# A change to a kernel

A Trainium2 kernel in raw Bass. Each change is traced through the code before it is run; then its result is given, and at the end why.

## The inputs

From the reference program:

~~~python
kernel_name = 'mk_early_fusion_d1_tok_img1024_r4_e8c935'
~~~

The reference program's inputs, by name, type and shape:

~~~text
x: float32 [32, 3, 64, 64]
txt: float32 [32, 32, 256]
L0_tok_ln1_w: float32 [768]
L0_tok_W: float32 [256, 768]
L0_tok_ln2_w: float32 [256]
L0_attn_Wq: float32 [256, 256]
L0_attn_bq: float32 [256]
L0_attn_Wk: float32 [256, 256]
L0_attn_bk: float32 [256]
L0_attn_Wv: float32 [256, 256]
L0_attn_bv: float32 [256]
L0_attn_Wo: float32 [256, 256]
L0_attn_bo: float32 [256]
L0_attn_Wks: float32 [256]
L0_attn_bks: float32 []
L0_ffn_shared_w1: float32 [256, 1024]
L0_ffn_shared_b1: float32 [1024]
L0_ffn_shared_w2: float32 [1024, 256]
L0_ffn_shared_b2: float32 [256]
L0_ffn_router_w: float32 [256, 8]
L0_ffn_router_b: float32 [8]
L0_ffn_exp_w1: float32 [8, 256, 1024]
L0_ffn_exp_b1: float32 [8, 1024]
L0_ffn_exp_w2: float32 [8, 1024, 256]
L0_ffn_exp_b2: float32 [8, 256]
~~~

## The kernel

This version passes the check below. Parts that the changes do not touch are left out, as marked.

~~~python
from contextlib import ExitStack
import numpy as np
import concourse.bass as bass
from concourse import mybir
F32 = mybir.dt.float32
BF16 = mybir.dt.bfloat16
F32R = mybir.dt.float32r
I32 = mybir.dt.int32
U32 = mybir.dt.uint32
ALU = mybir.AluOpType
ACT = mybir.ActivationFunctionType
AX = mybir.AxisListType
P = 128
IMAGES, CHANNELS, SIDE, PATCH = 32, 3, 64, 16
GRID = SIDE // PATCH
IMG_TOK = GRID * GRID
TXT_TOK = 32
SEQ = IMG_TOK + TXT_TOK
D = 256
KD = D // P
PD = CHANNELS * PATCH * PATCH
KP = PD // P
HEADS, HS = 16, 16
# ... lines 24 to 28 left out
TOKENS = IMAGES * SEQ
TILES = TOKENS // P
ROUNDS = 4
# ... lines 32 to 38 stand in the diff
SORTED = FIRST + SLOT_TILES
ORDERS = EXPERTS + 2
RING = 2
W1_AT, W2_AT = 0, KD * FF
SPLIT = W2_AT + KF * D
PIECE = 1024
KPAD = 64
def reach(engine, sem, n):
    if not isinstance(n, int) or n > 0:
        engine.wait_ge(sem, n)
class Chain:
    def __init__(self, engine, sem):
        self.engine, self.sem, self.n, self.base = engine, sem, 0, 0
    def ends(self, ins):
        ins.then_inc(self.sem, 1)
        self.n += 1
    def settled(self):
        self.engine.wait_ge(self.sem, self.base + self.n)
    def loop(self, i, first, per_turn):
        self.base, self.n = first + i * per_turn, 0
    def leave(self, first, per_turn, turns):
        assert self.n == per_turn, (self.n, per_turn)
        self.base, self.n = 0, first + per_turn * turns
def program(nc, a, out):
    ctx = ExitStack()
    with ctx:
        def sb(name, shape, dt=F32):
            return ctx.enter_context(nc.sbuf_tensor(name, shape, dt))
# ... lines 67 to 70 left out
        own = dram("own", [TOKENS, D])
        rows = dram("rows", [SLOT_TILES * P, D])
# ... lines 73 to 79 stand in the diff
        ones = sb("ones", [P, P], BF16)
        numbers = sb("numbers", [P, 64])
        vcols = sb("vcols", [P, 12])
        ln2_w = sb("ln2_w", [P, D])
        bo = sb("bo", [P, D])
        rb = sb("rb", [P, EXPERTS])
        rw = sb("rw", [P, KD, EXPERTS])
        w_t = sb("w_t", [P, 4, KD, D])
        h = sb("h", [P, TILES, D])
        xf = sb("xf", [P, TILES, D])
        ring = sb("ring", [P, RING, 2 * SPLIT], F32R)
        b1s = sb("b1s", [P, RING, FF])
# ... lines 92 to 103 stand in the diff
        bn = sb("bn", [P, 8, 6])
        mv = sb("mv", [P, 4, 2])
        ve = sb("ve", [P, 4])
        rstd = sb("rstd", [P, 4])
# ... lines 108 to 125 left out
        base = sb("base", [P, EXPERTS])
# ... lines 127 to 132 left out
        need = sb("need", [1, ALL_TILES], I32)
        free_f = sb("free_f", [1, EXPERTS])
        free_i = sb("free_i", [1, 2, EXPERTS], I32)
        with ExitStack() as early:
# ... lines 137 to 154 stand in the diff
        h_lo = sb("h_lo", [P, KF, P], F32R)
        x_hi = sb("x_hi", [P, KD, P], F32R)
        x_lo = sb("x_lo", [P, KD, P], F32R)
        y = sb("y", [P, D])
        spare_hidden = [sb("h_hi_spare", [P, KF, P], F32R), sb("h_lo_spare", [P, KF, P], F32R)]
        yr = raw[:, 0:YR_BUFS * TOP * D].rearrange("p (b c d) -> p b c d", b=YR_BUFS, c=TOP)
        sm_tri = xf_t[:, 0, 0, :]
        S = {n: sem(n) for n in (
# ... lines 163 to 169 stand in the diff
            "wo_mm", "hb_ready", "h_new", "xf_ready", "xf_kept", "xf_tr", "xf_put", "rt_mm", "rt_read", "rt_lg", "rt_exp",
            "xf_stored", "rank_mm", "cnt_ready", "slots_ready", "scattered", "w1_ready", "w2_ready",
# ... lines 172 to 176 left out
        SIDE_BANK = {"T": (6, 7, 6), "W": (7, 6, 7), "Q": (6, 7), "X": (6, 7, 6), "R": (7,), "K": (6, 7), "V": (6, 7)}
        def xn_puts(i, n):
            return KD * ((R_TILES + 1) * i + (n + 1 if n else 0))
        GROUPS = ([0], [1, 2], [3, 4, 5, 6], [7, 8, 9, 10], [11])
# ... lines 181 to 192 stand in the diff
            return tuple(a[n][o - 1] for n in ("exp_w1", "exp_w2", "exp_b1", "exp_b2"))
        def tile_rows(dst, j):
            i, n = divmod(j, R_TILES)
            if n == 0:
                return dst[R_IMG * i:R_IMG * (i + 1), 0:IMG_TOK, :]
# ... lines 198 to 200 left out
        def _(sp):
            sp.dma_start(px[:, 0], a["patches"][0:P, :]).then_inc(S["px0_loaded"], 16)
            sp.dma_start(tw_t[:], a["tok_w"].rearrange("(k p) d -> p k d", p=P)).then_inc(S["tw_loaded"], 16)
            for i in range(1, ROUNDS):
                sp.dma_start(px[:, i], a["patches"][P * i:P * (i + 1), :]).then_inc(S["px_loaded"], 16)
            for n, name in enumerate(("wq", "wk", "wv", "wo")):
                sp.dma_start(w_t[:, n], a[name].rearrange("(k p) d -> p k d", p=P)).then_inc(S["w_loaded"], 16)
# ... lines 208 to 211 left out
            sp.dma_start(sm_tri, a["c_tri"]).then_inc(S["tri_loaded"], 16)
            own_v = own.rearrange("(t p) d -> p t d", p=P)
            def store_round(i):
# ... lines 215 to 220 stand in the diff
            def load(t, table, row, first=False):
                if not first:
                    sp.wait_ge(S["x_tr"], t)
                sp.dma_start(xs[:], table[bass.ds(row, 1)].rearrange("o p d -> (o p) d")).then_inc(S["xs_loaded"], 16)
# ... lines 225 to 231 stand in the diff
            store_round(ROUNDS - 2)
# ... lines 233 to 235 left out
            sp.wait_ge(S["xf_stored"], 16 * ROUNDS)
            with sp.Fori(3, FIRST) as t:
                load(t, own_t, t)
            sp.wait_ge(S["scattered"], 16 * TOP * TILES)
# ... lines 240 to 249 left out
            for n, j in enumerate(COMBINED):
                sp.wait_ge(S["combined"], n + 1)
                sp.dma_start(tile_rows(out, j), h[:, j, :]).then_inc(S["out_stored"], 16)
            sp.wait_ge(S["out_stored"], 16 * TILES)
        @block.gpsimd
        def _(pool):
            g = nc.gpsimd
            g.memset(xf_s[:, 0, :], 0.0).then_inc(S["zero_set"], 1)
            g.memset(half[:], -0.5).then_inc(S["pool_set"], 1)
            g.memset(one8[:], 1.0).then_inc(S["fill_set"], 1)
            g.memset(pr[:], 0.0).then_inc(S["pool_set"], 1)
            g.memset(xn_t[:, :, :, SEQ:], 0.0).then_inc(S["fill_set"], 1)
            g.memset(order_f[:], 0.0).then_inc(S["fill_set"], 1)
            W_DST = ((raw[:, W1_AT:W2_AT].rearrange("p (k f) -> p k f", k=KD), S["raw1_loaded"]),
                     (raw[:, W2_AT:SPLIT].rearrange("p (k d) -> p k d", k=KF), S["raw2_loaded"]))
            def load_raw(o, layer):
                dst, loaded = W_DST[layer]
                g.dma_start(dst, weights_of(o)[layer].rearrange("(k p) c -> p k c", p=P)).then_inc(loaded, 16)
            def load_bias(o, layer):
                dst, loaded = ((b1s, b1_loaded), (b2s, b2_loaded))[layer]
# ... lines 270 to 274 left out
            def high_part(dst, piece):
                g.tensor_scalar(dst(0), piece, 1.0, 0.0, ALU.mult, ALU.add).then_inc(S["w_hi"], 1)
            def low_part(dst, piece, n):
                pool.wait_ge(S["w_hi"], n + 1)
                g.tensor_tensor(dst(SPLIT), piece, dst(0).bitcast(F32), ALU.subtract).then_inc(S["w_lo"], 1)
            PIECES = SPLIT // PIECE
            def split_layer(o, layer):
                pool.wait_ge(W_DST[layer][1], 16 * (o + 1))
                for c in range(PIECES // 2 * layer, PIECES // 2 * (layer + 1)):
                    dst, piece = split_piece(o, c)
# ... lines 285 to 290 left out
            def inverse_root(n, k, ready="ve_ready", done="rstd_ready", first=0):
                pool.wait_ge(S[ready], k)
                g.tensor_tensor(rstd[:, first:n], ve[:, first:n], half[:, first:n], ALU.pow).then_inc(S[done], 1)
            def head_root(i):
# ... lines 295 to 302 stand in the diff
            for layer in range(2):
# ... lines 304 to 307 left out
            def head_bias(i):
                pool.wait_ge(S["xn_ready"], R_TILES * (i + 1))
                for n in range(R_TILES):
# ... lines 311 to 323 stand in the diff
                pool.wait_ge(S["xf_ready"], R_TILES * i + n + 1)
                g.tensor_copy(xf[:, R_TILES * i + n, :], xf_s[:, n, :]).then_inc(S["xf_kept"], 1)
            head_bias(0)
            for i in range(ROUNDS):
# ... lines 328 to 354 stand in the diff
            for layer in range(2):
                load_raw(1, layer)
            pool.wait_ge(S["zeroed"], 16)
# ... lines 358 to 389 left out
        def _(act):
            s = nc.scalar
# ... lines 392 to 401 stand in the diff
                          xf_s[:, 0, :].unsqueeze(1).broadcast_to([P, SLOT_TILES, D])).then_inc(S["zeroed"], 16)
            act.wait_ge(S["pool_set"], 2)
            s.activation(pad[0:1, 0:1], half[0:1, 0:1], ACT.Exp).then_inc(S["pad_set"], 1)
            act.wait_ge(S["fill_set"], 3)
            def xn_tile(i, n):
                act.wait_ge(S["xn_tr"], R_TILES * i + n + 1)
                src = ps[:, SIDE_BANK["T"][n], 0:KD * P].rearrange("p (k c) -> p k c", k=KD)
                for k in range(KD):
                    for g in ((0, 1), (0,), (1,))[n]:
                        toks, at_t = (IMG_TOK, 0) if n == 0 else (TXT_TOK, IMG_TOK)
                        c = 4 * toks * g if n == 0 else 0
# ... lines 413 to 418 stand in the diff
                             bias=vcols[:, 8 + k:9 + k]).then_inc(S["k_put"], 1)
            def values(i, n):
                act.wait_ge(S["v_mm"], 2 * i + n + 1)
# ... lines 422 to 435 stand in the diff
                    .then_inc(S["xf_put"], 1)
            def router_exp(i):
                act.wait_ge(S["rt_lg"], i + 1)
                s.activation(g_exp[:], g_lg[:], ACT.Exp).then_inc(S["rt_exp"], 1)
# ... lines 440 to 466 stand in the diff
                s.copy(x_hi[:].rearrange("p k c -> p (k c)"), ps[:, 5, 0:KD * P]).then_inc(S["x_high"], 1)
# ... lines 468 to 494 left out
        def _(dve):
# ... lines 496 to 502 left out
            def variance(first, last, parts):
                ch.settled()
                for i in range(first, last):
                    ch.ends(e.bn_aggr(mv[:, i, :], bn[:, parts * i:parts * (i + 1), :]))
                ch.settled()
# ... lines 508 to 514 stand in the diff
                    dve.wait_ge(S["pn_tr"], 2 * i + c + 1)
                    e.tensor_copy(pn_t[:, i, lo:hi].rearrange("p k c -> p (k c)"), ps[:, bank, 0:P * (hi - lo)])\
                        .then_inc(S["pn_put"], 1)
            def embed(first, last):
# ... lines 519 to 522 left out
                for i in range(first, last):
                    ch.ends(e.scalar_tensor_tensor(h[:, R_TILES * i, :], h[:, R_TILES * i, :], rstd[:, i:i + 1],
                                                   pos[:], ALU.mult, ALU.add))
            dve.wait_ge(S["px0_loaded"], 16)
            statistics(2, 0, pixels(0))
            variance(0, 1, 2)
# ... lines 529 to 534 stand in the diff
                    .then_inc(S["w_put"], 1)
# ... lines 536 to 543 left out
            dve.wait_ge(S["rstd_tok"], 2)
# ... lines 545 to 547 left out
            dve.wait_ge(S["c_loaded"], 16 * C_LOADS)
            dve.wait_ge(S["rstd_tok"], 3)
# ... lines 550 to 553 left out
            def spread(i, signal):
# ... lines 555 to 561 left out
                e.tensor_scalar(ve[:, 0:R_TILES], mv[:, 0:R_TILES, 1], EPS, None, ALU.add).then_inc(S[signal], 1)
            def normalise(i, dst, signal):
                for n in range(R_TILES):
                    e.tensor_scalar(dst[:, n, :], h[:, R_TILES * i + n, :], mv[:, n, 0:1], rstd[:, n:n + 1],
                                    ALU.subtract, ALU.mult).then_inc(S[signal], 1)
# ... lines 567 to 616 stand in the diff
                h_n = h[:, R_TILES * i + n, :]
                e.tensor_tensor(h_n, ps[:, SIDE_BANK["W"][n], 0:D], h_n, ALU.add).then_inc(S["h_new"], 1)
# ... lines 619 to 621 left out
            def tail_normalise(i):
                dve.wait_ge(S["zeroed"], 16)
                dve.wait_ge(S["rstd_tail"], i + 1)
                reach(dve, S["xf_kept"], R_TILES * i)
                normalise(i, xf_s, "xf_ready")
# ... lines 627 to 630 left out
            def router_logits(i):
                dve.wait_ge(S["rt_mm"], i + 1)
                e.tensor_tensor(g_lg[:], ps[:, SIDE_BANK["R"][0], 0:R_TILES * EXPERTS]
                                .rearrange("p (n e) -> p n e", e=EXPERTS),
                                rb[:].unsqueeze(1).broadcast_to(R8), ALU.add).then_inc(S["rt_read"], 1)
# ... lines 636 to 639 left out
            def choose(i):
# ... lines 641 to 655 left out
                for c in range(TOP):
                    e.tensor_tensor(pick[:, c, R_TILES * i:R_TILES * (i + 1), :],
                                    numbers[:, 43:43 + EXPERTS].unsqueeze(1).broadcast_to(R8),
                                    g_idf[:, :, c:c + 1].broadcast_to(R8), ALU.is_equal).then_inc(S["cnt_ready"], 1)
# ... lines 660 to 663 left out
            head_normalise(0)
            turned(3)
            dve.wait_ge(S["xn_tr"], R_TILES)
            for i in range(1, ROUNDS):
# ... lines 668 to 710 stand in the diff
                dve.wait_ge(S["cnt_ready"], TOP * ROUNDS)
                e.tensor_tensor(cnt[:], pick[:, 0], pick[:, 1], ALU.add).then_inc(S["cnt_ready"], 1)
# ... lines 713 to 738 left out
            def tables():
# ... lines 740 to 743 left out
                dve.wait_ge(S["fill_set"], 3)
# ... lines 745 to 765 left out
            def bias1(t, started=True):
                s_ = slot_of(t)
                for n in range(2):
# ... lines 769 to 771 left out
                    e.tensor_tensor(hp[:, 512 * n:512 * (n + 1)], ps[:, n, :],
                                    b1s[:, bass.ds(s_, 1), 512 * n:512 * (n + 1)]
                                    .rearrange("p o f -> p (o f)"), ALU.add).then_inc(S["hp_ready"], 1)
            def h_evac(t):
                for n in range(2):
                    dve.wait_ge(S["ht_hi"], 2 * t + n + 1)
                    hi, lo = hidden(t)
                    e.tensor_tensor(lo[:, 4 * n:4 * n + 4].rearrange("p k c -> p (k c)"), ps[:, 2 + n, :],
                                    hi[:, 4 * n:4 * n + 4].rearrange("p k c -> p (k c)").bitcast(F32),
                                    ALU.subtract).then_inc(S["ht_put"], 1)
            def bias2(t):
                s_ = slot_of(t)
                dve.wait_ge(S["l2"], t + 1)
                e.tensor_tensor(y[:], ps[:, 4, 0:D], b2s[:, bass.ds(s_, 1), :]
                                .rearrange("p o f -> p (o f)"), ALU.add).then_inc(S["y_ready"], 1)
# ... lines 787 to 847 left out
            def add_shared(t):
                h_j = h[:, t - SLOT_TILES, :]
                dve.wait_ge(S["l2"], t + 1)
                e.tensor_tensor(h_j, ps[:, y_bank(t), 0:D], h_j, ALU.add).then_inc(S["y_ready"], 1)
# ... lines 852 to 871 left out
        def _(pe):
            t_ = nc.tensor
            pe.wait_ge(S["c0_loaded"], 16 * 2)
            def embed(i):
# ... lines 876 to 882 stand in the diff
                    pe.wait_ge(S["w_put"], KP)
                pe.wait_ge(S["pn_put"], 2 * (i + 1))
                for k in range(KP):
                    last = t_.matmul(ps[:, 1 + i, 0:D], pn_t[:, i, k, :], tw_t[:, k, :], start=k == 0, stop=k == KP - 1)
                last.then_inc(S["tok_mm"], 1)
            def transpose_xn(i, n):
                if n == 2:
                    pe.wait_ge(S["xn_put"], xn_puts(i, 1))
                elif i:
                    pe.wait_ge(S["v_put"], 2 * i - 1 + n)
                else:
                    pe.wait_ge(S["pn_put"], 2 * (ROUNDS - 1))
                pe.wait_ge(S["xn_ready"], R_TILES * i + n + 1)
                for k in range(KD):
                    last = t_.transpose(ps[:, SIDE_BANK["T"][n], P * k:P * (k + 1)], xn[:, n, P * k:P * (k + 1)],
                                        ident[:])
                last.then_inc(S["xn_tr"], 1)
            def project(i, n):
                w, r = divmod(n, 2)
                pe.wait_ge(S["xn_put"], xn_puts(i, 3))
# ... lines 903 to 909 stand in the diff
                last.then_inc(S["proj"], 1)
            def make_values(i, n):
                if i < 2:
                    pe.wait_ge(S["k_put"], 2 * i + n + 1)
# ... lines 914 to 923 left out
            def output(i, n):
                if n == 2:
                    pe.wait_ge(S["h_new"], R_TILES * i + 1)
                elif i + 2 < ROUNDS:
                    pe.wait_ge(S["xn_put"], xn_puts(i + 2, 2 + n))
                elif i + 1 < ROUNDS:
                    pe.wait_ge(S["v_put"], 2 * (i + 1) + 2)
                elif n == 0:
                    pe.wait_ge(S["rt_read"], i)
                else:
                    pe.wait_ge(S["xf_put"], R_TILES * i)
                pe.wait_ge(S["o_put"], 8 * (i + 1))
                for k in range(KD):
                    last = t_.matmul(ps[:, SIDE_BANK["W"][n], 0:D], o_t[:, k, n, :], w_t[:, 3, k, :],
                                     start=k == 0, stop=k == KD - 1)
                last.then_inc(S["wo_mm"], 1)
            def transpose_xf(i, n):
                if i + 2 < ROUNDS and n < 2:
                    pe.wait_ge(S["k_put"], 2 * (i + 2) + n + 1)
                elif n == 2:
                    pe.wait_ge(S["xf_put"], R_TILES * i + 1)
                pe.wait_ge(S["xf_ready"], R_TILES * i + n + 1)
                for k in range(KD):
                    last = t_.transpose(ps[:, SIDE_BANK["X"][n], P * k:P * (k + 1)], xf_s[:, n, P * k:P * (k + 1)],
                                        ident[:])
                last.then_inc(S["xf_tr"], 1)
            def route(i):
                pe.wait_ge(S["xf_put"], R_TILES * (i + 1))
                for n in range(R_TILES):
                    for k in range(KD):
                        last = t_.matmul(ps[:, SIDE_BANK["R"][0], 8 * n:8 * n + 8], xf_t[:, n, k, :], rw[:, k, :],
# ... lines 955 to 1002 stand in the diff
            for n in range(R_TILES):
# ... lines 1004 to 1009 left out
            scores(0, 0)
            for i in range(ROUNDS):
                before, after = i > 0, i + 1 < ROUNDS
                for u in range(UNITS):
# ... lines 1014 to 1055 stand in the diff
                pe.wait_ge(S["tok_done"], 1)
                last = t_.matmul(ps[:, 6, 0:TILES * EXPERTS], tri[:], cnt[:].rearrange("p t e -> p (t e)"),
# ... lines 1058 to 1065 left out
            def x_transpose(t, first=False):
                pe.wait_ge(S["xs_loaded"], 16 * (t + 1))
                if first:
                    pe.wait_ge(S["o_put"], 8 * ROUNDS)
# ... lines 1070 to 1157 left out
def constants():
# ... lines 1159 to 1161 left out
    bias = np.where(k < q, f(0), np.where(k == q, times, f(-1e30))).astype(f)
    odd = ((np.arange(P) // HS) % 2).astype(f)
    parity = np.stack([1 - odd, odd, (1 - odd) * f(HS ** -0.5), odd * f(HS ** -0.5)], 1).astype(f)
# ... lines 1165 to 1173 left out
    return {"c_ident": np.eye(P, dtype=f), "c_bias": np.tile(bias, (2, 1)), "c_parity": parity, "c_numbers": numbers,
            "c_pos": np.tile(pe, (P // IMG_TOK, 1)),
# ... lines 1176 to 1200 left out
~~~

## The check

Each version is built for the chip and then run in the instruction-level simulator with its race detector on. The run must end, and the outputs must be finite and agree with the reference within bounds. A version can fail by a data race, a semaphore race, a deadlock, NaN or inf, wrong values, a read of memory that it has not written, or a refusal by the build. The simulator fills memory that was never written with NaN and refuses most reads of bytes that still belong to an earlier tile.

## Change 1, to the kernel above

~~~diff
--- before.py
+++ after.py
@@ -32,7 +32,14 @@
 R_IMG = IMAGES // ROUNDS
 R_TOK = R_IMG * SEQ
 R_TILES = R_TOK // P
-UNITS = 8
+UNITS = 4
+QUAD = 4
+THIRD = 16
+THIRDS = SEQ // THIRD
+HALF = P // HS
+WIDTHS = tuple(THIRD * (t + 1) for t in range(THIRDS))
+STARTS = tuple(QUAD * sum(WIDTHS[:t]) for t in range(THIRDS))
+ROW = QUAD * sum(WIDTHS)
 SLOT_TILES = TOP * TOKENS // P + EXPERTS - 1
 ALL_TILES = TILES + SLOT_TILES
 FIRST = 7
@@ -73,7 +80,7 @@
         ys = dram("ys", [SLOT_TILES * P, D])
         ps = ctx.enter_context(nc.psum_tensor("ps", [P, 8, 512], F32))
         ident = sb("ident", [P, P])
-        attn_bias = sb("attn_bias", [2 * SEQ, SEQ])
+        attn_bias = sb("attn_bias", [P, ROW])
         parity = sb("parity", [P, 4])
         pos = sb("pos", [P, D])
         tri = sb("tri", [P, P], BF16)
@@ -92,12 +99,15 @@
         b2s = sb("b2s", [P, RING, D])
         xn = sb("xn", [P, R_TILES, D])
         xn_t = sb("xn_t", [P, KD, R_IMG, KPAD])
-        lg = sb("lg", [2 * SEQ, 2, 8, SEQ])
-        pr = sb("pr", [2 * SEQ, 2, 8, KPAD])
-        mx = sb("mx", [2 * SEQ, 2, 8])
-        sm = sb("sm", [2 * SEQ, 2, 8])
-        rs = sb("rs", [2 * SEQ, 2, 8])
-        p_t = sb("p_t", [KPAD + SEQ, 2, 4 * 2 * SEQ])
+        qx = sb("qx", [P, KD, HALF, R_IMG, SEQ])
+        lg = sb("lg", [P, 2, ROW])
+        pr = sb("pr", [P, 2, THIRDS, QUAD, KPAD])
+        mx = sb("mx", [P, 2, THIRDS, QUAD])
+        sm = sb("sm", [P, 2, THIRDS, QUAD])
+        rs = sb("rs", [P, 2, THIRDS, QUAD])
+        p_t = sb("p_t", [KPAD + SEQ, 2, 2, THIRDS * P])
+        q_s = sb("q_s", [P, KD, R_TOK])
+        bq4 = sb("bq4", [P, KD])
         o_t = sb("o_t", [P, KD, R_TILES, P])
         xf_s = sb("xf_s", [P, R_TILES, D])
         xf_t = sb("xf_t", [P, R_TILES, KD, P])
@@ -137,18 +147,17 @@
             def sb_early(name, shape):
                 return early.enter_context(nc.sbuf_tensor(name, shape, F32))
             px = sb_early("px", [P, ROUNDS, PD])
-            pn = sb_early("pn", [P, ROUNDS, PD])
             pn_t = sb_early("pn_t", [P, ROUNDS, KP, P])
             tw_t = sb_early("tw_t", [P, KP, D])
+            bias3 = sb_early("bias3", [P, THIRDS, SEQ])
         xs = sb("xs", [P, D])
         raw = sb("raw", [P, SPLIT])
         with ExitStack() as middle:
             def sb_middle(name, shape):
                 return middle.enter_context(nc.sbuf_tensor(name, shape, F32))
-            qx = sb_middle("qx", [P, 2, KD, R_IMG, 2, SEQ])
             k_t = sb_middle("k_t", [P, 2, KD, R_TOK])
             v = sb_middle("v", [P, 2, R_IMG // 2, D])
-            o_odd = sb_middle("o_odd", [P, KD, 4 * SEQ])
+            o_odd = sb_middle("o_odd", [P, 2, QUAD * SEQ])
         hp = sb("hp", [P, FF])
         hg = sb("hg", [P, FF])
         h_hi = sb("h_hi", [P, KF, P], F32R)
@@ -163,7 +172,7 @@
             "c0_loaded", "c_loaded", "px0_loaded", "px_loaded", "tw_loaded", "tri_loaded", "w_loaded", "txt_loaded",
             "raw1_loaded", "raw2_loaded",
             "b1_0", "b1_1", "b2_0", "b2_1", "w_hi", "w_lo", "pad_set",
-            "zeroed", "zero_set", "fill_set", "vec_step", "pool_set", "ve_tok", "rstd_tok", "ve_tail", "rstd_tail",
+            "qx_zeroed", "bias3_loaded", "bias_set", "bq4_set", "q0_spread", "q1_spread", "zeroed", "zero_set", "fill_set", "vec_step", "pool_set", "ve_tok", "rstd_tok", "ve_tail", "rstd_tail",
             "w_put", "pn_ready", "pn_tr", "pn_put", "tok_mm", "tok_done",
             "ve_ready", "rstd_ready", "xn_ready", "xn_tr", "xn_put", "proj", "q_put", "k_put", "v_mm", "v_put",
             "scores", "logits", "shifted", "expd", "recip", "probs", "pr_tr", "pt_put", "av", "o_put",
@@ -181,12 +190,15 @@
         COMBINED = sum(GROUPS, [])
         assert sorted(COMBINED) == list(range(TILES))
         assert all(j <= FIRST + b for b, group in enumerate(GROUPS) for j in group)
+        def third(buf, n, t):
+            return buf[:, n % 2, STARTS[t]:STARTS[t] + QUAD * WIDTHS[t]].rearrange("p (b k) -> p b k", b=QUAD)
         def hidden(t):
             return spare_hidden if isinstance(t, int) and t == ALL_TILES - 2 else (h_hi, h_lo)
         def y_bank(t):
             return 5 if isinstance(t, int) and t == ALL_TILES - 1 else 4
         block = ctx.enter_context(nc.Block())
-        C_LOADS = 8
+        C_LOADS = 7
+        q_spread = [S["q0_spread"], S["q1_spread"]]
         def weights_of(o):
             if o in (0, ORDERS - 1):
                 return a["shared_w1"], a["shared_w2"], a["shared_b1"], a["shared_b2"]
@@ -215,6 +227,17 @@
                 sp.wait_ge(S["xf_kept"], R_TILES * (i + 1))
                 sp.dma_start(own_v[:, R_TILES * i:R_TILES * (i + 1), :], xf[:, R_TILES * i:R_TILES * (i + 1), :])\
                     .then_inc(S["xf_stored"], 16)
+            def spread_queries(i):
+                for k in range(KD):
+                    sp.wait_ge(S["q_put"], KD * i + k + 1)
+                    if i == 0:
+                        sp.wait_ge(S["qx_zeroed"], 1)
+                    else:
+                        sp.wait_ge(S["scores"], UNITS * (i - 1) + 2 * (k + 1))
+                    for j in range(HALF):
+                        rows_j = slice(HS * j, HS * (j + 1))
+                        sp.dma_start(qx[rows_j, k, j].rearrange("p b q -> p (b q)"), q_s[rows_j, k, :])\
+                            .then_inc(q_spread[k], 16)
             ys_v = ys.rearrange("(t p) d -> t p d", p=P)
             rows_t = rows.rearrange("(t p) d -> t p d", p=P)
             own_t = own.rearrange("(t p) d -> t p d", p=P)
@@ -225,7 +248,10 @@
             def store(n):
                 sp.wait_ge(S["y_ready"], FIRST + n + 1)
                 sp.dma_start(ys_v[bass.ds(n, 1)].rearrange("o p d -> (o p) d"), y[:]).then_inc(S["y_stored"], 16)
+            for i in range(ROUNDS - 1):
+                spread_queries(i)
             store_round(0)
+            spread_queries(ROUNDS - 1)
             store_round(1)
             sp.wait_ge(S["xf_stored"], 16 * 2)
             load(0, own_t, 0, first=True)
@@ -295,8 +321,13 @@
                 inverse_root(R_TILES, 1 + i)
             pool.wait_ge(S["pool_set"], 2)
             inverse_root(1, 1, "ve_tok", "rstd_tok")
+            g.memset(qx[:], 0.0).then_inc(S["qx_zeroed"], 1)
             inverse_root(4, 2, "ve_tok", "rstd_tok", first=1)
             inverse_root(1, 3, "ve_tok", "rstd_tok")
+            pool.wait_ge(S["bias3_loaded"], 16 * HALF)
+            for t, (at, w) in enumerate(zip(STARTS, WIDTHS)):
+                g.tensor_copy(attn_bias[:, at:at + QUAD * w].rearrange("p (b k) -> p b k", k=w),
+                              bias3[:, t:t + 1, 0:w].broadcast_to([P, QUAD, w])).then_inc(S["bias_set"], 1)
             head_root(0)
             inverse_root(4, 4, "ve_tok", "rstd_tok", first=1)
             pool.wait_ge(S["tok_done"], 1)
@@ -311,13 +342,12 @@
                     h_n = h[:, R_TILES * i + n, :]
                     g.tensor_tensor(h_n, h_n, bo[:], ALU.add).then_inc(S["hb_ready"], 1)
             def multiply(n):
-                if n < 0:
-                    return
                 pool.wait_ge(S["recip"], n + 1)
-                reach(pool, S["pr_tr"], n - 1)
-                g.tensor_tensor(pr[:, n % 2, :, 0:SEQ], lg[:, n % 2],
-                                rs[:, n % 2].unsqueeze(2).broadcast_to([2 * SEQ, 8, SEQ]), ALU.mult)\
-                    .then_inc(S["probs"], 1)
+                reach(pool, S["pr_tr"], 2 * (n - 1))
+                for t, w in enumerate(WIDTHS):
+                    g.tensor_tensor(pr[:, n % 2, t, :, 0:w], third(lg, n, t),
+                                    rs[:, n % 2, t].unsqueeze(2).broadcast_to([P, QUAD, w]), ALU.mult)\
+                        .then_inc(S["probs"], 1)
             def tail_root(i):
                 inverse_root(R_TILES, i + 1, "ve_tail", "rstd_tail")
             def keep(i, n):
@@ -328,27 +358,26 @@
                 before, after = i > 0, i + 1 < ROUNDS
                 dst, piece = split_piece(0, i)
                 for u in range(UNITS):
-                    multiply(UNITS * i + u - 1)
+                    multiply(UNITS * i + u)
                     if after and u == 0:
                         head_root(i + 1)
                     if after and u == 1:
                         head_bias(i + 1)
-                    if u == 3:
+                    if u == 1:
                         if i == 0:
                             for layer in range(2):
                                 pool.wait_ge(W_DST[layer][1], 16)
                         high_part(dst, piece)
-                    if u == 4:
-                        low_part(dst, piece, i)
-                    if before and u == 5:
+                    if before and u == 2:
                         tail_root(i - 1)
-                    if before and u == 7:
+                    if before and u == 3:
                         for n in range(R_TILES):
                             keep(i - 1, n)
+                    if u == 3:
+                        low_part(dst, piece, i)
             pool.wait_ge(S["w_lo"], PIECES)
             for layer in range(2):
                 tell_weights(0, layer)
-            multiply(UNITS * ROUNDS - 1)
             tail_root(ROUNDS - 1)
             for n in range(R_TILES):
                 keep(ROUNDS - 1, n)
@@ -392,10 +421,13 @@
             for dst, src in ((ident, a["c_ident"]), (vcols, a["vcols"])):
                 act.dma_start(dst[:], src).then_inc(S["c0_loaded"], 16)
             for dst, src in ((numbers, a["c_numbers"]),
-                             (parity, a["c_parity"]), (pos, a["c_pos"]), (attn_bias, a["c_bias"]),
+                             (parity, a["c_parity"]), (pos, a["c_pos"]),
                              (ln2_w, a["ln2_w"].partition_broadcast(P)), (bo, a["bo"].partition_broadcast(P)),
                              (rb, a["rb"].partition_broadcast(P)), (rw, a["rw"].rearrange("(k p) e -> p k e", p=P))):
                 act.dma_start(dst[:], src).then_inc(S["c_loaded"], 16)
+            for j in range(HALF):
+                act.dma_start(bias3[HS * j:HS * (j + 1)],
+                              a["c_bias"][0:SEQ].rearrange("(t q) k -> q t k", q=THIRD)).then_inc(S["bias3_loaded"], 16)
             act.wait_ge(S["zero_set"], 1)
             act.wait_ge(S["txt_loaded"], 16 * ROUNDS)
             act.dma_start(rows.rearrange("(t p) d -> p t d", p=P)[:],
@@ -413,6 +445,14 @@
                         s.copy(xn_t[:, k, 4 * g:4 * g + 4, at_t:at_t + toks].rearrange("p (a c) t -> p c a t", a=2),
                                src[:, k, c:c + 4 * toks].rearrange("p (c a t) -> p c a t", c=2, a=2))\
                             .then_inc(S["xn_put"], 1)
+            def queries(i, k):
+                if i == 0:
+                    act.wait_ge(S["bq4_set"], 1)
+                else:
+                    act.wait_ge(q_spread[k], 16 * HALF * i)
+                act.wait_ge(S["proj"], 4 * i + k + 1)
+                s.activation(q_s[:, k, :], ps[:, SIDE_BANK["Q"][k], 0:R_TOK], ACT.Identity,
+                             bias=bq4[:, k:k + 1], scale=HS ** -0.5).then_inc(S["q_put"], 1)
             def keys(i, k):
                 act.wait_ge(S["proj"], 4 * i + 2 + k + 1)
                 s.activation(k_t[:, i % 2, k, :], ps[:, SIDE_BANK["K"][k], 0:R_TOK], ACT.Identity,
@@ -422,14 +462,13 @@
                 s.copy(v[:, i % 2, 2 * n:2 * n + 2, :].rearrange("p b c -> p (b c)"), ps[:, SIDE_BANK["V"][n], :])\
                     .then_inc(S["v_put"], 1)
             def exps(n):
-                act.wait_ge(S["shifted"], n + 1)
+                act.wait_ge(S["shifted"], THIRDS * (n + 1))
                 s.activation(lg[:, n % 2], lg[:, n % 2], ACT.Exp).then_inc(S["expd"], 1)
             def put(n):
-                if n < 0:
-                    return
-                act.wait_ge(S["pr_tr"], n + 1)
                 reach(act, S["av"], n - 1)
-                s.copy(p_t[:, n % 2, :], ps[0:KPAD + SEQ, 2 + n % 2, 0:8 * SEQ]).then_inc(S["pt_put"], 1)
+                for c in range(2):
+                    act.wait_ge(S["pr_tr"], 2 * n + c + 1)
+                    s.copy(p_t[:, n % 2, c, :], ps[0:KPAD + SEQ, 2 + c, 0:THIRDS * P]).then_inc(S["pt_put"], 1)
             def ffn_input(i, n):
                 act.wait_ge(S["xf_tr"], R_TILES * i + n + 1)
                 s.copy(xf_t[:, n].rearrange("p k c -> p (k c)"), ps[:, SIDE_BANK["X"][n], 0:KD * P])\
@@ -440,27 +479,38 @@
             for n in range(R_TILES):
                 xn_tile(0, n)
             for k in range(KD):
+                queries(0, k)
+            for k in range(KD):
                 keys(0, k)
+            exps(0)
             for i in range(ROUNDS):
                 before, after = i > 0, i + 1 < ROUNDS
                 for u in range(UNITS):
-                    put(UNITS * i + u - 2)
-                    exps(UNITS * i + u)
-                    if u == 1:
-                        if i > 1:
-                            router_exp(i - 2)
+                    n = UNITS * i + u
+                    if u == 0:
                         values(i, 0)
                         values(i, 1)
-                    if after and u in (2, 3):
-                        for n in ((0, 1), (2,))[u - 2]:
-                            xn_tile(i + 1, n)
-                    if after and u in (6, 7):
-                        keys(i + 1, u - 6)
-                    if before and u == 7:
-                        for n in range(R_TILES):
-                            ffn_input(i - 1, n)
-            put(UNITS * ROUNDS - 2)
-            put(UNITS * ROUNDS - 1)
+                    if i > 1 and u == 1:
+                        router_exp(i - 2)
+                    if after and u == 1:
+                        xn_tile(i + 1, 0)
+                        xn_tile(i + 1, 1)
+                    if u < 3:
+                        exps(n + 1)
+                    if after and u == 3:
+                        keys(i + 1, 0)
+                    put(n)
+                    if after and u == 1:
+                        xn_tile(i + 1, 2)
+                    if after and u == 2:
+                        queries(i + 1, 0)
+                        queries(i + 1, 1)
+                    if after and u == 3:
+                        keys(i + 1, 1)
+                        exps(n + 1)
+                    if before and u == 3:
+                        for m in range(R_TILES):
+                            ffn_input(i - 1, m)
             router_exp(ROUNDS - 2)
             def x_evac(t):
                 act.wait_ge(S["x_tr"], t + 1)
@@ -508,7 +558,7 @@
                 e.tensor_scalar(ve[:, first:last], mv[:, first:last, 1], EPS, None, ALU.add)\
                     .then_inc(S["ve_tok"], 1)
             def scale_patches(i):
-                e.tensor_scalar(pn[:, i, :], px[:, i, :], mv[:, i, 0:1], rstd[:, i:i + 1], ALU.subtract, ALU.mult)\
+                e.tensor_scalar(px[:, i, :], px[:, i, :], mv[:, i, 0:1], rstd[:, i:i + 1], ALU.subtract, ALU.mult)\
                     .then_inc(S["pn_ready"], 1)
             def turned(i):
                 for c, (bank, lo, hi) in enumerate(((7, 0, 4), (0, 4, KP))):
@@ -529,6 +579,7 @@
             dve.wait_ge(S["rstd_tok"], 1)
             scale_patches(0)
             dve.wait_ge(S["c0_loaded"], 16 * 2)
+            e.tensor_scalar(bq4[:], vcols[:, KP:KP + KD], HS ** -0.5, None, ALU.mult).then_inc(S["bq4_set"], 1)
             dve.wait_ge(S["tw_loaded"], 16)
             for k in range(KP):
                 e.tensor_scalar(tw_t[:, k, :], tw_t[:, k, :], vcols[:, k:k + 1], None, ALU.mult)\
@@ -567,50 +618,46 @@
             def head_normalise(i):
                 dve.wait_ge(S["rstd_ready"], 1 + i)
                 normalise(i, xn, "xn_ready")
-            def queries(i, k):
-                dve.wait_ge(S["proj"], 4 * i + k + 1)
-                for par in range(2):
-                    e.tensor_scalar(qx[:, i % 2, k, :, par, :],
-                                    ps[:, SIDE_BANK["Q"][k], 0:R_TOK].rearrange("p (b q) -> p b q", q=SEQ),
-                                    vcols[:, 6 + k:7 + k], parity[:, 2 + par:3 + par], ALU.add, ALU.mult)\
-                        .then_inc(S["q_put"], 1)
             def shift(n):
                 b = n % 2
-                reach(dve, S["probs"], n - 1)
+                reach(dve, S["probs"], THIRDS * (n - 1))
                 dve.wait_ge(S["scores"], n + 1)
-                e.tensor_tensor(lg[:, b], ps[0:2 * SEQ, b, 0:8 * SEQ].rearrange("p (n k) -> p n k", k=SEQ),
-                                attn_bias[:].unsqueeze(1).broadcast_to([2 * SEQ, 8, SEQ]), ALU.add)\
-                    .then_inc(S["logits"], 1)
+                e.tensor_tensor(lg[:, b], ps[:, b, 0:ROW], attn_bias[:], ALU.add).then_inc(S["logits"], 1)
                 dve.wait_ge(S["logits"], n + 1)
-                ch.ends(e.reduce_max(mx[:, b], lg[:, b], AX.X))
-                ch.settled()
-                e.tensor_tensor(lg[:, b], lg[:, b], mx[:, b].unsqueeze(2).broadcast_to([2 * SEQ, 8, SEQ]),
-                                ALU.subtract).then_inc(S["shifted"], 1)
+                for t in range(THIRDS):
+                    ch.ends(e.reduce_max(mx[:, b, t], third(lg, n, t), AX.X))
+                ch.settled()
+                for t, w in enumerate(WIDTHS):
+                    e.tensor_tensor(third(lg, n, t), third(lg, n, t),
+                                    mx[:, b, t].unsqueeze(2).broadcast_to([P, QUAD, w]), ALU.subtract)\
+                        .then_inc(S["shifted"], 1)
             def denominators(n):
+                b = n % 2
+                dve.wait_ge(S["expd"], n + 1)
+                for t in range(THIRDS):
+                    ch.ends(e.reduce_sum(sm[:, b, t], third(lg, n, t), AX.X))
+                ch.settled()
+                e.reciprocal(rs[:, b], sm[:, b]).then_inc(S["recip"], 1)
+            def select(n):
                 if n < 0:
                     return
-                b = n % 2
-                dve.wait_ge(S["expd"], n + 1)
-                ch.ends(e.reduce_sum(sm[:, b], lg[:, b], AX.X))
-                ch.settled()
-                e.reciprocal(rs[:, b], sm[:, b]).then_inc(S["recip"], 1)
-            def select(i, g):
-                dve.wait_ge(S["av"], UNITS * i + 4 * g + 4)
+                i, u = divmod(n, UNITS)
+                k, g = divmod(u, 2)
+                dve.wait_ge(S["av"], n + 1)
                 reach(dve, S["wo_mm"], R_TILES * i)
-                for k in range(KD):
-                    o2 = ps[:, 4:6, :].rearrange("p c (a x) -> p (c a) x", a=2)[:, :, 2 * SEQ * k:2 * SEQ * (k + 1)]\
-                        .rearrange("p b (a q) -> p b a q", a=2)
-                    odd = o_odd[:, k].rearrange("p (b q) -> p b q", b=4)
-                    reach(dve, S["o_put"], 8 * i + 4 * g + 2 * k - 2)
-                    ch.ends(e.tensor_scalar(odd, o2[:, :, 1, :],
-                                            parity[:, 1:2], vcols[:, 10 + k:11 + k], ALU.mult, ALU.add))
-                    ch.settled()
-                    for dst, at_q, n_q in (
-                            (o_t[:, k, 0, 4 * IMG_TOK * g:4 * IMG_TOK * (g + 1)], 0, IMG_TOK),
-                            (o_t[:, k, 1 + g, :], IMG_TOK, TXT_TOK)):
-                        e.scalar_tensor_tensor(
-                            dst.rearrange("p (b q) -> p b q", b=4), o2[:, :, 0, at_q:at_q + n_q], parity[:, 0:1],
-                            odd[:, :, at_q:at_q + n_q], ALU.mult, ALU.add).then_inc(S["o_put"], 1)
+                o2 = ps[:, 4:6, :].rearrange("p e (a x) -> p (e a) x", a=2)[:, :, 0:2 * SEQ]\
+                    .rearrange("p b (a q) -> p b a q", a=2)
+                odd = o_odd[:, n % 2].rearrange("p (b q) -> p b q", b=QUAD)
+                reach(dve, S["o_put"], 2 * (n - 1))
+                ch.ends(e.tensor_scalar(odd, o2[:, :, 1, :], parity[:, 1:2], vcols[:, 10 + k:11 + k],
+                                        ALU.mult, ALU.add))
+                ch.settled()
+                for dst, at_q, n_q in (
+                        (o_t[:, k, 0, 4 * IMG_TOK * g:4 * IMG_TOK * (g + 1)], 0, IMG_TOK),
+                        (o_t[:, k, 1 + g, :], IMG_TOK, TXT_TOK)):
+                    e.scalar_tensor_tensor(
+                        dst.rearrange("p (b q) -> p b q", b=QUAD), o2[:, :, 0, at_q:at_q + n_q], parity[:, 0:1],
+                        odd[:, :, at_q:at_q + n_q], ALU.mult, ALU.add).then_inc(S["o_put"], 1)
             def residual(i, n):
                 dve.wait_ge(S["hb_ready"], R_TILES * (i + 1))
                 dve.wait_ge(S["wo_mm"], R_TILES * i + n + 1)
@@ -668,43 +715,40 @@
                 dve.wait_ge(S["tok_mm"], i + 1)
                 statistics(1, i, [ps[:, 1 + i, 0:D]])
             variance(1, ROUNDS, 1)
-            queries(0, 0)
             dve.wait_ge(S["tri_loaded"], 16)
             ch.ends(e.tensor_copy(tri[:], sm_tri))
             dve.wait_ge(S["rstd_tok"], 4)
             embed(1, ROUNDS)
             ch.settled()
             e.memset(ones[:], 1.0).then_inc(S["tok_done"], 1)
-            queries(0, 1)
+            dve.wait_ge(S["bias_set"], THIRDS)
+            shift(0)
             for i in range(ROUNDS):
                 before, after = i > 0, i + 1 < ROUNDS
                 for u in range(UNITS):
-                    if u == 6:
-                        select(i, 0)
-                    shift(UNITS * i + u)
-                    denominators(UNITS * i + u - 1)
+                    n = UNITS * i + u
+                    if after and u == 1:
+                        head_normalise(i + 1)
+                    denominators(n)
+                    if before and u == 2:
+                        residual(i - 1, 1)
+                    select(n - 1)
+                    if before and u == 3:
+                        tail_normalise(i - 1)
+                    if n + 1 < UNITS * ROUNDS:
+                        shift(n + 1)
                     if after and u == 0:
                         spread(i + 1, "ve_ready")
                     if i > 1 and u == 0:
                         router_logits(i - 2)
-                    if after and u == 1:
-                        head_normalise(i + 1)
                     if i > 1 and u == 1:
                         choose(i - 2)
+                    if before and u == 1:
+                        residual(i - 1, 0)
                     if before and u == 2:
-                        select(i - 1, 1)
-                    if before and u == 4:
-                        residual(i - 1, 0)
-                        residual(i - 1, 1)
-                    if before and u == 5:
                         residual(i - 1, 2)
                         tail_spread(i - 1)
-                    if after and u in (5, 6):
-                        queries(i + 1, u - 5)
-                    if before and u == 6:
-                        tail_normalise(i - 1)
-            denominators(UNITS * ROUNDS - 1)
-            select(ROUNDS - 1, 1)
+            select(UNITS * ROUNDS - 1)
             router_logits(ROUNDS - 2)
             choose(ROUNDS - 2)
             def count():
@@ -876,7 +920,7 @@
                 pe.wait_ge(S["pn_ready"], i + 1)
                 for bank, lo, hi in ((7, 0, 4), (0, 4, KP)):
                     for k in range(lo, hi):
-                        last = t_.transpose(ps[:, bank, P * (k - lo):P * (k - lo + 1)], pn[:, i, P * k:P * (k + 1)],
+                        last = t_.transpose(ps[:, bank, P * (k - lo):P * (k - lo + 1)], px[:, i, P * k:P * (k + 1)],
                                             ident[:])
                     last.then_inc(S["pn_tr"], 1)
                 if i == 0:
@@ -903,7 +947,7 @@
                 if w == 0:
                     reach(pe, S["h_new"], R_TILES * (i - 2) + 2 + r)
                 else:
-                    pe.wait_ge(S["q_put"], 4 * i + 2 * (r + 1))
+                    pe.wait_ge(S["q_put"], KD * i + r + 1)
                 for k in range(KD):
                     last = t_.matmul(ps[:, SIDE_BANK["QK"[w]][r], 0:R_TOK], w_t[:, w, k, P * r:P * (r + 1)],
                                      xn_t[:, k, :, 0:SEQ], start=k == 0, stop=k == KD - 1)
@@ -955,48 +999,43 @@
                                          start=k == 0, stop=k == KD - 1)
                 last.then_inc(S["rt_mm"], 1)
             def scores(i, u):
-                g, r = divmod(u, 4)
-                if u == 0:
-                    pe.wait_ge(S["q_put"], 4 * (i + 1))
-                    pe.wait_ge(S["k_put"], 2 * (i + 1))
-                reach(pe, S["logits"], UNITS * i + u - 1)
-                for b in range(4):
-                    for k in range(KD):
-                        c, at_b = SEQ * (4 * g + b), SEQ * block_of(b, k)
-                        last = t_.matmul(ps[0:2 * SEQ, u % 2, at_b:at_b + SEQ],
-                                         qx[32 * r:32 * (r + 1), i % 2, k, 4 * g + b].rearrange("p a q -> p (a q)"),
-                                         k_t[32 * r:32 * (r + 1), i % 2, k, c:c + SEQ], start=True, stop=True)
+                k, g = divmod(u, 2)
+                n = UNITS * i + u
+                if g == 0:
+                    pe.wait_ge(q_spread[k], 16 * HALF * (i + 1))
+                    pe.wait_ge(S["k_put"], KD * i + k + 1)
+                reach(pe, S["logits"], n - 1)
+                for t, (at, w) in enumerate(zip(STARTS, WIDTHS)):
+                    for b in range(QUAD):
+                        c = QUAD * g + b
+                        last = t_.matmul(ps[:, n % 2, at + w * b:at + w * (b + 1)],
+                                         qx[:, k, :, c, THIRD * t:THIRD * (t + 1)],
+                                         k_t[:, i % 2, k, SEQ * c:SEQ * c + w], start=True, stop=True)
                 last.then_inc(S["scores"], 1)
-            def block_of(b, k):
-                return 4 * (b // 2) + 2 * k + b % 2
             def transpose_probs(n):
-                if n < 0:
-                    return
-                b2 = n % 2
-                pe.wait_ge(S["probs"], n + 1)
-                reach(pe, S["pt_put"], n - 1)
-                for c in range(4):
-                    last = t_.transpose(ps[0:KPAD + SEQ, 2 + b2, 2 * SEQ * c:2 * SEQ * (c + 1)],
-                                        pr[:, b2, 2 * c:2 * c + 2, :].rearrange("p n k -> p (n k)")
-                                        [:, 0:KPAD + SEQ], ident[0:2 * SEQ, 0:2 * SEQ])
-                last.then_inc(S["pr_tr"], 1)
+                pe.wait_ge(S["probs"], THIRDS * (n + 1))
+                for c in range(2):
+                    reach(pe, S["pt_put"], 2 * (n - 1) + c + 1)
+                    for t in range(THIRDS):
+                        last = t_.transpose(ps[0:KPAD + SEQ, 2 + c, P * t:P * (t + 1)],
+                                            pr[:, n % 2, t, 2 * c:2 * c + 2, :].rearrange("p b k -> p (b k)")
+                                            [:, 0:KPAD + SEQ], ident[:])
+                    last.then_inc(S["pr_tr"], 1)
             def attend(n):
-                if n < 0:
-                    return
                 i, u = divmod(n, UNITS)
-                g, r = divmod(u, 4)
-                pe.wait_ge(S["pt_put"], UNITS * i + u + 1)
+                k, g = divmod(u, 2)
+                pe.wait_ge(S["pt_put"], 2 * (n + 1))
                 if u == 0:
                     pe.wait_ge(S["v_put"], 2 * (i + 1))
-                if r == 0:
-                    reach(pe, S["o_put"], 8 * i + 4 * g)
-                for b in range(4):
-                    for k in range(KD):
-                        keys, c = slice(KPAD * (b % 2), KPAD * (b % 2) + SEQ), 2 * (b // 2) + k
-                        at_b = 256 * (b // 2) + 2 * SEQ * k
-                        last = t_.matmul(ps[32 * r:32 * (r + 1), 4 + b % 2, at_b:at_b + 2 * SEQ],
-                                         v[keys, i % 2, 2 * g + b // 2, P * k + 32 * r:P * k + 32 * (r + 1)],
-                                         p_t[keys, u % 2, 2 * SEQ * c:2 * SEQ * (c + 1)], start=True, stop=True)
+                reach(pe, S["o_put"], 2 * n)
+                for c in range(2):
+                    for r in range(4):
+                        for b in range(2):
+                            keys = slice(KPAD * b, KPAD * b + SEQ)
+                            last = t_.matmul(ps[32 * r:32 * (r + 1), 4 + b, 256 * c:256 * c + 2 * SEQ],
+                                             v[keys, i % 2, 2 * g + c, P * k + 32 * r:P * k + 32 * (r + 1)],
+                                             p_t[keys, n % 2, c, :].rearrange("p (t j q) -> p j t q", t=THIRDS, j=HALF)
+                                             [:, 2 * r:2 * r + 2], start=True, stop=True)
                 last.then_inc(S["av"], 1)
             for i in range(ROUNDS - 1):
                 embed(i)
@@ -1014,42 +1053,37 @@
                     n = UNITS * i + u
                     if u + 1 < UNITS:
                         scores(i, u + 1)
-                    if after and u == 3:
-                        transpose_xn(i + 1, 2)
-                    if before and u == 4:
-                        output(i - 1, 1)
-                    if after and u == 5:
-                        project(i + 1, 1)
-                    if after and u == 6:
-                        project(i + 1, 2)
-                    if before and u == 7:
-                        transpose_xf(i - 1, 0)
-                    transpose_probs(n - 1)
-                    attend(n - 2)
-                    if u == 1:
+                    if u == 0:
                         make_values(i, 0)
                         make_values(i, 1)
-                    if after and u == 2:
+                    if after and u == 1:
                         transpose_xn(i + 1, 0)
                         transpose_xn(i + 1, 1)
-                    if before and u == 3:
+                    if before and u == 2:
+                        output(i - 1, 2)
+                    if after and u == 3:
+                        project(i + 1, 2)
+                    transpose_probs(n)
+                    if after and u == 1:
+                        transpose_xn(i + 1, 2)
+                    if before and u == 1:
                         output(i - 1, 0)
-                    if before and u == 4:
-                        output(i - 1, 2)
-                    if after and u == 4:
+                    if after and u == 2:
                         project(i + 1, 0)
-                    if after and u == 6:
+                    if after and u == 3:
                         project(i + 1, 3)
+                    attend(n)
+                    if before and u == 1:
+                        output(i - 1, 1)
+                    if after and u == 2:
+                        project(i + 1, 1)
                 if after:
                     scores(i + 1, 0)
                 if before:
-                    transpose_xf(i - 1, 1)
-                    transpose_xf(i - 1, 2)
+                    for n in range(R_TILES):
+                        transpose_xf(i - 1, n)
                     if after:
                         route(i - 1)
-            transpose_probs(UNITS * ROUNDS - 1)
-            attend(UNITS * ROUNDS - 2)
-            attend(UNITS * ROUNDS - 1)
             route(ROUNDS - 2)
             def rank():
                 pe.wait_ge(S["cnt_ready"], TOP * ROUNDS + 1)
~~~

### Trace

1. Hunks in order.
 - Constants: UNITS 8 to 4. QUAD=4, THIRDS=3, HALF=8, WIDTHS=(16,32,48), STARTS=(0,64,192), ROW=384.
 - Buffers: `attn_bias`, `lg`, `pr`, `mx`, `sm`, `rs` and `p_t` are reshaped. `qx` becomes permanent; `q_s` and `bq4` are new. `pn` is removed, and `bias3` joins the early stack.
 - Semaphores: `qx_zeroed`, `bias3_loaded`, `bias_set`, `bq4_set`, `q0_spread` and `q1_spread` are new. C_LOADS becomes 7.
 - SP: `spread_queries` does DMAs q_s to qx.
 - Pool: memset of qx, copies to `attn_bias`, three multiplies per unit, new loop placement.
 - ACT: seven fewer-plus-new loads, `queries`, `exps` and `put` on new counts, new loop.
 - DVE: in-place `px`, `bq4`, new `shift`, `denominators` and per-unit `select`, new loop.
 - PE: transposes read `px`, `scores` use banks 0/1, probabilities use banks 2/3, `attend` uses banks 4/5, new loop order with side banks 6/7.

2. Early stack against its reuse, in bytes per partition. px 0..12288, pn_t ..24576, tw_t ..30720, bias3 ..31296. Over it: xs 1024, raw 16384 to 17408, k_t 6144 to 23552, v 8192 to 31744. Does `v` overwrite `bias3` before Pool has copied it? Slot 0 of v ends at 27648, so only slot 1 touches it. Slot 1 is written in round 1, after `dve.wait_ge(S["bias_set"], THIRDS)` and the whole chain behind `shift(0)`. No collision.

3. Constant loads: the ACT list now has numbers, parity, pos, ln2_w, bo, rb, rw, which is seven, equal to C_LOADS. `bias3_loaded` gets eight increments of 16 and Pool waits `16 * HALF`. Counts agree.

4. Query path. `queries(i,k)` for i>0 waits `q_spread[k]` at 128·i, the sum of all eight DMAs of each earlier round, so no partial count can satisfy it. SP waits `q_put` 2i+k+1, and for i>0 `scores` 4(i-1)+2(k+1), which covers both units of that k. PE waits 128(i+1). For i=0 the zeroing is ordered by `qx_zeroed`. The overwrite of qx is guarded both ways.

5. Score layout: stationary `qx[:, k, :, c, 16t:16t+16]` has 8·16=128 columns, moving operand w columns, output at `at + w*b`, last 192+48·4=384. That lies inside a 512-word bank. Each matmul is its own group, so the bank-wide clearing of written bits harms nothing.

6. Probabilities: `pr` columns beyond w stay zero from the memset. The transpose gives 112 rows by 128 columns at 128t, ending at 384. `p_t` columns are (t j q); heads 2r and 2r+1 give 2·3·16=96 columns. The outputs go to bank 4+b at 256c. `select` flattens (e a), giving image order (b,c), the same order as the former b%2, b//2 layout. Values match.

7. Semaphore run, round 0. Each `select(n)` adds two to `o_put`. Is `attend(n)`, which waits `o_put >= 2*n`, served?
 - n=0: `reach` with 0 emits no wait.
 - n=1: needs 2, from `select(0)` in DVE u=1. That select waits av 1, and `wo_mm` 0 is skipped.
 - n=2 needs 4 and n=3 needs 6, from DVE u=2 and u=3.
 ACT at u=2 does `put(2)` and then the two queries. The second query waits `proj` 6, from `project(1, 1)` after `attend(2)`; that needs only `select(1)`. At u=3 PE does `project(1, 2)`, `transpose_probs(3)`, `project(1, 3)`, `attend(3)`, `scores(1, 0)`. DVE then does `shift(4)` on scores 5. Round 0 proceeds.

8. Round 1, u=0. PE: `scores(1, 1)`, values, `transpose_probs(4)`, `attend(4)` waiting `o_put` 8. DVE: `denominators(4)`, `select(3)`. For n=3, divmod gives i=0, so no `wo_mm` wait applies, and `o_put` reaches 8. `attend(4)` runs and av becomes 5. DVE continues with `shift(5)`.

9. Round 1, u=1. DVE order: `head_normalise(2)`, `denominators(5)`, `select(4)`. For n=4, divmod gives i=1, u=0, so `reach(dve, S["wo_mm"], R_TILES * i)` waits for 3. Who brings it to 3? `wo_mm` rises once per `output` call, so `output(0,0)`, `output(0,1)` and `output(0,2)` must all finish.
 PE order at u=1: `scores(1, 2)`, `transpose_xn(2, 0)`, `transpose_xn(2, 1)`, `transpose_probs(5)`, `transpose_xn(2, 2)`, `output(0, 0)`, `attend(5)`, then `output(0, 1)`. `output(0, 2)` is at u=2. Before `attend(5)`, `wo_mm` can be at most 1.

10. Can `attend(5)` pass? `reach(pe, S["o_put"], 2 * n)` asks for 10. Selects 0 to 3 supply 8, and the other two come only from `select(4)`, since both `scalar_tensor_tensor` increments follow its `wo_mm` wait. So PE cannot pass `attend(5)` with `o_put` at 8 below 10, and DVE holds at `wo_mm` 1 below 3. Each needs the other, and both streams are in order. The old loop had one wait per group of four units, with the outputs issued earlier.

11. Could another place release it? `output(0,2)` also waits `h_new` 1, from `residual(0, 0)`, which stands after `select(4)` in DVE's u=1. That is a second closed cycle between the same engines. The entire PE and DVE loops are printed, and no hidden line in them issues an `output` earlier.

12. Other places before that point. In-place `scale_patches` writes px after `variance` has settled the statistics, and PE waits `pn_ready`; the statistics and the rewrite are both on DVE with `settled()` between. Side banks: keys in bank 6/7 follow `q_put` KD·i+r+1; `transpose_xn` follows `v_put`; `transpose_xn(i, 2)` follows `xn_puts(i,1)`. `lg` reuse waits `probs` 3(n-1), and `p_t` reuse waits `av` n-1. None shows an unordered access in round 0.

13. Forecast. The cycle at round 1, unit 1 does not depend on timing: `select(4)` requires outputs queued behind `attend(5)`, which requires `select(4)`. No certain fault was found earlier, so the run should stop there with PE and DVE waiting on each other. Some risk remains in the shape rules for a three-dimensional stationary operand, on which the Trainium skill does not say.

Verdict before the run: it deadlocks (chance of passing: 3 in 100).

### Result

The version was refused by the build.

~~~text
AssertionError: ran out of SBUF while allocating tensor h_lo (dt.float32r[128, 8, 128]); need 4096B, have 3904B (base=225440, top=229344)
  line 1232, in kernel: arrays = build(nc, inputs)
  line 1226, in build: program(nc, aps, out, **kw)
  line 164, in program: h_lo = sb("h_lo", [P, KF, P], F32R)
  line 73, in sb: return ctx.enter_context(nc.sbuf_tensor(name, shape, dt))
~~~

## Trying a fix

The message says `h_lo` needs 4096 B and only 3904 B lie below the top. The new permanent `qx` takes 2·8·8·48·4 = 24576 B per partition. With `h_lo`, `x_hi`, `x_lo`, `y` and the two spares, 15360 B are still wanted: 11456 B too many. The queries are dead by then, so `qx` belongs in the middle stack again. Placed last, it starts 33280 B after the early base, past `bias3`'s end at 31296. Steps 9 and 10 also found a real cycle: `select(4)` against `attend(5)`. `select(4)` overwrites data of outputs 0 and 1 only, so both must precede `attend(5)`. `output(0, 1)` needs `xn_tile(2, 2)`, which ACT queues behind `exps(6)`, itself behind `select(4)` through `shift(6)`; it must move too.

~~~diff
--- before.py
+++ after.py
@@ -100,5 +100,4 @@
         xn = sb("xn", [P, R_TILES, D])
         xn_t = sb("xn_t", [P, KD, R_IMG, KPAD])
-        qx = sb("qx", [P, KD, HALF, R_IMG, SEQ])
         lg = sb("lg", [P, 2, ROW])
         pr = sb("pr", [P, 2, THIRDS, QUAD, KPAD])
@@ -159,4 +158,5 @@
             v = sb_middle("v", [P, 2, R_IMG // 2, D])
             o_odd = sb_middle("o_odd", [P, 2, QUAD * SEQ])
+            qx = sb_middle("qx", [P, KD, HALF, R_IMG, SEQ])
         hp = sb("hp", [P, FF])
         hg = sb("hg", [P, FF])
@@ -496,4 +496,5 @@
                         xn_tile(i + 1, 0)
                         xn_tile(i + 1, 1)
+                        xn_tile(i + 1, 2)
                     if u < 3:
                         exps(n + 1)
@@ -501,6 +502,4 @@
                         keys(i + 1, 0)
                     put(n)
-                    if after and u == 1:
-                        xn_tile(i + 1, 2)
                     if after and u == 2:
                         queries(i + 1, 0)
@@ -645,5 +644,5 @@
                 k, g = divmod(u, 2)
                 dve.wait_ge(S["av"], n + 1)
-                reach(dve, S["wo_mm"], R_TILES * i)
+                reach(dve, S["wo_mm"], R_TILES * i - (1 if u == 0 else 0))
                 o2 = ps[:, 4:6, :].rearrange("p e (a x) -> p (e a) x", a=2)[:, :, 0:2 * SEQ]\
                     .rearrange("p b (a q) -> p b a q", a=2)
@@ -1069,4 +1068,5 @@
                     if before and u == 1:
                         output(i - 1, 0)
+                        output(i - 1, 1)
                     if after and u == 2:
                         project(i + 1, 0)
@@ -1074,6 +1074,4 @@
                         project(i + 1, 3)
                     attend(n)
-                    if before and u == 1:
-                        output(i - 1, 1)
                     if after and u == 2:
                         project(i + 1, 1)
~~~

The late stack should end at 216224 and the middle stack at 229024, both below 229344. `select(4)` waits `wo_mm` 2, `select(5)` waits 3, and `output(0, 2)` needs only `residual(0, 0)`, so the cycle opens. The late buffers now lie over `qx`, whose last reads precede `o_put` 32. What remains is risk from left-out waits at the early-to-middle reuse and from operand shapes that no run has reached yet. Chance of passing: 66 in 100.

The patched version was refused by the build.

~~~text
AssertionError: matmul: the stationary operand (lhsT) lowers to [[6144, 128], [384, 8], [1, 16]], which must be a [K, M] pattern with exactly one free dimension (got 3 dims including the partition dim); slice or rearrange lhsT so its free dims merge (the compiler back end: "RHS AP can only have one free dimension")
  line 1224, in build: program(nc, aps, out, **kw)
  line 914, in program: @block.tensor
  line 1048, in _: scores(0, 0)
  line 1010, in scores: last = t_.matmul(ps[:, n % 2, at + w * b:at + w * (b + 1)],
~~~

### A second try, on top of the first

The SBUF refusal is gone: allocation passed. The build then stopped at `scores(0, 0)` in PE, so the order changes of the first try have not been run yet. The new fault was hidden behind the first. The stationary operand `qx[:, k, :, c, 16t:16t+16]` takes 16 columns from each of 8 head rows that lie R_IMG·SEQ = 384 elements apart. It lowers to `[384, 8], [1, 16]`, two free dimensions that cannot merge, and a matmul takes one. Step 13 had named this shape as a risk. A repair can put those 128 columns side by side in (j q) order. Query 48b + 16t + q is 16(3b + t) + q, so `qx` as `[P, KD, 24, HALF, THIRD]` does that at the same size, and only the destination of `spread_queries` and the read in `scores` follow. The other stationary operands, `v` and the flattened `pr`, have one free dimension.

~~~diff
--- before.py
+++ after.py
@@ -158,5 +158,5 @@
             v = sb_middle("v", [P, 2, R_IMG // 2, D])
             o_odd = sb_middle("o_odd", [P, 2, QUAD * SEQ])
-            qx = sb_middle("qx", [P, KD, HALF, R_IMG, SEQ])
+            qx = sb_middle("qx", [P, KD, R_IMG * THIRDS, HALF, THIRD])
         hp = sb("hp", [P, FF])
         hg = sb("hg", [P, FF])
@@ -237,5 +237,6 @@
                     for j in range(HALF):
                         rows_j = slice(HS * j, HS * (j + 1))
-                        sp.dma_start(qx[rows_j, k, j].rearrange("p b q -> p (b q)"), q_s[rows_j, k, :])\
+                        sp.dma_start(qx[rows_j, k, :, j, :],
+                                     q_s[rows_j, k, :].rearrange("p (b q) -> p b q", q=THIRD))\
                             .then_inc(q_spread[k], 16)
             ys_v = ys.rearrange("(t p) d -> t p d", p=P)
@@ -1009,5 +1010,5 @@
                         c = QUAD * g + b
                         last = t_.matmul(ps[:, n % 2, at + w * b:at + w * (b + 1)],
-                                         qx[:, k, :, c, THIRD * t:THIRD * (t + 1)],
+                                         qx[:, k, THIRDS * c + t].rearrange("p j q -> p (j q)"),
                                          k_t[:, i % 2, k, SEQ * c:SEQ * c + w], start=True, stop=True)
                 last.then_inc(S["scores"], 1)
~~~

The stationary operand becomes one run of 128 elements in the former column order, so transposes, `attend` and `select` keep their layout. `qx` keeps 24576 B, and the eight DMAs per k keep their counts; each writes 24 runs of 16 elements per partition. The remaining risks are the moving operand of `attend`, which has three free dimensions, the left-out waits, and the order changes of the first try, none of which has run. Chance of passing: 66 in 100.

The patched version passed the check.

The pass confirms that the version fits SBUF, builds and ends with right values in the simulator; it was not run on a chip. It cures both refusals. The added order, `output(i - 1, 1)` before `attend(n)` and `xn_tile(i + 1, 2)` before `exps(n + 1)`, together with the wait reduced by one at `u == 0`, answers the deadlock of steps 9 to 11, and no run tested it alone. That all reuse of the early and middle bytes is ordered rests partly on lines left out here; for that the pass is the only evidence. "`output(0, 2)` needs only `residual(0, 0)`": it also waits `o_put` 8. "The other stationary operands" leaves out, among others, `pn_t`, `w_t`, `o_t` and `xf_t`, whose printed slices also have one free dimension.

## Why change 1 failed

The deciding rule, from the first message, is that an allocation must not end past `top`. Before the change the queries took 12288 bytes per partition in `middle`, whose bytes `hp` to `spare_hidden` reuse: that stack took 28160 against 27648 for the tail, so its own end set the peak. The change shrank the stack to 15872, and the tail became the peak, on a fixed part grown by 34216 before padding.

The second fault has its own rule, from the second message: the free dimensions of a stationary operand must merge into one. The old `qx` met it because its last two dimensions, parity and query, lay side by side and were flattened before the matmul.

On a chip. The build refuses this version, so no program exists and nothing reaches a chip.

The trace in hindsight. Step 2 laid out only the early stack and, over it, the buffers up to `v`, relative to the early stack's own start, in order to test reuse. No step formed the total or asked what moving `qx` out of `sb_middle` costs, so fit was assumed.

The printed buffers before `xs` come to 174836 bytes. With `xs` and `raw` (17408) and the tail (27648) that is 219892, above the roughly 208 KiB (212992) that the Trainium skill's SBUF page gives as usable. The kernel before the change gives 186188 at its middle peak. That the 16 KiB scratch lies below the tensors is likely, since `top` is near 224 KiB.

Steps 9 to 11 follow from the printed code, but that deadlock ranks behind a refusal and was never run. The patched version lacks it, through the wait reduced by one at `u == 0` and the earlier `output(i - 1, 1)` and `xn_tile(i + 1, 2)`.

Step 13 named the stationary operand as a risk, and the second run bore it out. Step 5 had counted its 128 columns without asking whether they lie at one stride.

Step 1's "seven fewer-plus-new loads" is wrong: one `c_loaded` load goes and eight `bias3` loads come.

To carry over. When a change moves a large buffer out of a stack whose bytes later buffers reuse, add up both peaks, the stack's end and the later tail's end, against the usable SBUF before tracing semaphores. Then check that each new stationary operand has a single stride over its columns.
